# A change to a kernel

A Trainium2 kernel in raw Bass. Each change is traced through the code before it is run; then its result is given, and at the end why.

## The inputs

From the reference program:

~~~python
kernel_name = 'mk_seq_postln_d2_jaxref_r8_99eb1a'
~~~

The reference program's inputs, by name, type and shape:

~~~text
L0_attn_x: float32 [2, 1024, 128]
L0_attn_Wq: float32 [512, 128]
L0_attn_Wk: float32 [512, 128]
L0_attn_Wv: float32 [1024, 128]
L0_attn_Wg: float32 [1024, 128]
L0_attn_Wo: float32 [128, 1024]
L0_attn_gn_weight: float32 [1024]
L0_attn_gn_bias: float32 [1024]
L0_ffn_norm1_w: float32 [128]
L0_ffn_norm2_w: float32 [128]
L0_ffn_Wq: float32 [128, 128]
L0_ffn_Wdkv: float32 [64, 128]
L0_ffn_Wuk: float32 [128, 64]
L0_ffn_Wuv: float32 [128, 64]
L0_ffn_Wo: float32 [128, 128]
L0_ffn_ln_g: float32 [64]
L0_ffn_ln_b: float32 [64]
L0_ffn_gate_w: float32 [4, 128]
L0_ffn_gate_b: float32 [4]
L0_ffn_W1: float32 [4, 512, 128]
L0_ffn_b1: float32 [4, 512]
L0_ffn_W2: float32 [4, 128, 512]
L0_ffn_b2: float32 [4, 128]
L1_attn_Wq: float32 [128, 128]
L1_attn_bq: float32 [128]
L1_attn_Wk: float32 [128, 128]
L1_attn_bk: float32 [128]
L1_attn_Wv: float32 [128, 128]
L1_attn_bv: float32 [128]
L1_attn_Wo: float32 [128, 128]
L1_ffn_weight: float32 [128, 128]
~~~

## The kernel

This version passes the check below. Parts that the changes do not touch are left out, as marked.

~~~python
from contextlib import ExitStack
from itertools import accumulate
import concourse.bass as bass
from concourse import mybir
import numpy as np
F32 = mybir.dt.float32
BF16 = mybir.dt.bfloat16
I32 = mybir.dt.int32
U32 = mybir.dt.uint32
ALU = mybir.AluOpType
ACT = mybir.ActivationFunctionType
AX = mybir.AxisListType
P = 128
B, T = 2, 1024
NT = T // P
NTILE = B * NT
RH, RD, RV = 8, 64, 128
AH, AD = 16, 8
HG = 4
NG = AH // HG
NS = 3
VROWS, VW = 32, AD + 1
KV = 64
NE, HID = 4, 512
EM = HID // P
PARTS = 3
HALF = 64
Q_OF, K_OF = (0, 0, 0, 1, 1, 1, 2), (0, 1, 2, 0, 1, 2, 0)
NPROD = len(Q_OF)
SROWS = NPROD * AD
MROWS = SROWS + PARTS
EROWS = MROWS + 2
RSQRT_SEED = float(0x5F3759DF)
MASKED = -1e30
NEG = -1e9
QSCALE = AD ** -0.5
C = 512
QT = C // P
MAXIMA = HG * QT
O_LAG, N_LAG, Y_LAG = 2, 4, 6
SORTED = NT + NE - 1
W1S = 4
PROBS = 3
def as_bf16(a):
    u = np.ascontiguousarray(a, dtype=np.float32).view(np.uint32)
    half = ((u + 0x7FFF + ((u >> 16) & 1)) >> 16).astype(np.uint16)
    return np.ascontiguousarray(half).view(np.float32)
def constants():
# ... lines 49 to 77 left out
    c["c_kcos"] = np.tile(cos8, (AH, 1)).astype(f)
    c["c_ksin"] = np.tile(sin8, (AH, 1)).astype(f)
# ... lines 80 to 106 left out
def swap_halves(w):
    return w.reshape(AH, 2, AD // 2, -1)[:, ::-1].reshape(AH * AD, -1)
# ... lines 109 to 143 left out
class Arena:
    def __init__(self, tensor, words):
        self.tensor, self.words, self.at, self.most = tensor, words, 0, 0
    def tile(self, *shape, dtype=F32, rows=P):
# ... lines 148 to 153 left out
        if dtype != F32:
            a = a.bitcast(dtype)
        if len(shape) == 1:
            return a
        names = " ".join("abcde"[:len(shape)])
        sizes = {k: s for k, s in zip("abcde", shape)}
        return a.rearrange(f"p ({names}) -> p {names}", **sizes)
def build(nc, d, out, phases=5):
    ctx = ExitStack()
    with ctx:
        words = 52000
        A = Arena(ctx.enter_context(nc.sbuf_tensor("arena", [P, words], F32)), words)
        PS = ctx.enter_context(nc.psum_tensor("banks", [P, 8, 512], F32))
        def sem(name):
            return ctx.enter_context(nc.semaphore(name))
        def bank(b):
            return PS[:, b, :]
        def pair(q):
            return PS[:, 2 * q:2 * q + 2, :].rearrange("p b n -> p (b n)")
        q_dram = nc.dram_tensor("q_products", [2, B, P, NPROD, T], BF16, kind="Internal").ap()
        k_dram = nc.dram_tensor("k_products", [2, B, P, NPROD, T], BF16, kind="Internal").ap()
        xs_dram = [nc.dram_tensor(f"sorted_rows_{b}", [SORTED * P, P + 1], F32, kind="Internal").ap() for b in range(B)]
        ys_dram = [nc.dram_tensor(f"expert_rows_{b}", [T + SORTED * P, P], F32, kind="Internal").ap() for b in range(B)]
        X = A.tile(NTILE, P)
        ident = A.tile(P)
        masks = A.tile(12, P, dtype=BF16)
        identb = masks[:, 9, :]
        stats = A.tile(NTILE, 6)
        mv = A.tile(NTILE, 2)
        newt = A.tile(2, 16)
        rstd = A.tile(16)
        epst = A.tile(2)
        sq = A.tile(P)
        xss, xrr, shift = A.tile(NTILE), A.tile(NTILE), A.tile(NTILE)
        U = A.tile(NTILE, P)
        common_end = A.at
        wqk, wv, wg = A.tile(2 * RH * RD), A.tile(RH * RV), A.tile(RH * RV)
        wo = A.tile(RH, P)
        gn = A.tile(2, RH)
        decay, gchunk = A.tile(RH * P), A.tile(4 * P)
        rcos, rsin = A.tile(NT, RD // 2), A.tile(NT, RD // 2)
        gq, gk = A.tile(RH), A.tile(RH)
        stacks_at = A.at
        XT = A.tile(NTILE, P)
        rc, rs = A.tile(2 * RH * RD), A.tile(2 * RH * RD)
        rot = [A.tile(2 * RH * RD) for _ in range(2)]
        outputs_at = A.at
        qd = [A.tile(RH * RD) for _ in range(2)]
        kd = [A.tile(RH * RD) for _ in range(2)]
        qkT = A.tile(8, P)
        vv = [A.tile(RH, P) for _ in range(2)]
        sm = A.tile(RH, P)
        state = [A.tile(4 * P) for _ in range(2)]
        stdec = A.tile(4 * P)
        oc = [A.tile(RH, P) for _ in range(2)]
        wmean, gvar, grs, gnt = A.tile(RH), A.tile(RH), A.tile(RH), A.tile(2, RH)
        osq = A.tile(RH, P)
        on = A.tile(RH, P)
        sig = A.tile(RH, P)
        ga = A.tile(RH, P)
        uu = A.tile(RH, P)
        retention_end = A.at
        V = A.tile(B, NT, AH, VW)
        mx = [A.tile(2, MAXIMA) for _ in range(2)]
        nm1, nm2 = A.tile(P, rows=MAXIMA), A.tile(P, rows=MAXIMA)
        nmp = [A.tile(PARTS, P, dtype=BF16, rows=MAXIMA) for _ in range(2)]
        pick_at = A.at
        kq = [[A.tile(C) for _ in range(2)] for _ in range(2)]
        hn_at = A.at
        rem = [[A.tile(C) for _ in range(2)] for _ in range(2)]
        parts = [[A.tile(PARTS, C, dtype=BF16) for _ in range(2)] for _ in range(2)]
        lst, lmv = A.tile(QT, 6), [A.tile(QT, 2) for _ in range(2)]
        lvar, lrs, ltmp = ([A.tile(QT) for _ in range(2)] for _ in range(3))
        latent_at = A.at
        wq2, wuk2 = A.tile(2, P), A.tile(2, P, rows=KV)
        wdkv, wuv = A.tile(KV), A.tile(P, rows=KV)
        norms, lnp = A.tile(2), A.tile(2, rows=KV)
        latent_end = A.at
        wout, token, bqs = A.tile(P), A.tile(NT), A.tile(1)
        table_at = A.at
        tab_cos, tab_sin = A.tile(T), A.tile(T)
        group_at = A.at
        hn_, hT = [A.tile(QT, P) for _ in range(2)], [A.tile(C) for _ in range(2)]
        lat, latT = [A.tile(QT, KV) for _ in range(2)], [A.tile(C, rows=KV) for _ in range(2)]
        raw = [[A.tile(C) for _ in range(2)] for _ in range(2)]
        group_end = A.at
        A.at = common_end
        Pr = [A.tile(HG, C) for _ in range(PROBS)]
        assert A.at <= stacks_at
        A.at = stacks_at
        slots = [(A.tile(2, 2, C, dtype=BF16), A.tile(2, T, dtype=BF16)) for _ in range(NS)]
        Qs, Ks = zip(*slots[1:], slots[0])
        assert A.at <= outputs_at
        A.at = outputs_at
        tw, twp, twn = A.tile(P), A.tile(P), A.tile(P)
        tsum, tsc, thalf = A.tile(1), A.tile(1), A.tile(1)
        ones = A.tile(P)
        t_xT = A.tile(NTILE, P)
        osb = A.tile(2, 512)
        rden = A.tile(NT // 2, HG)
        On = A.tile(NT, P)
        OT = A.tile(T)
        h2T, yg = A.tile(T), A.tile(NT, P)
        b2, w2 = A.tile(NE * P), A.tile(NE * EM, P)
        assert A.at <= retention_end
        A.at = table_at
        w1 = [A.tile(HID) for _ in range(W1S)]
        assert A.at <= group_at
        A.at = group_at
        xs, hsT, hid = A.tile(SORTED, P + 1), A.tile(SORTED * P), [A.tile(HID) for _ in range(2)]
        hn = A.tile(NT, P + 1)
        assert A.at <= group_end
        A.at = latent_at
        wqkv, bqk, bv = A.tile(3, P), A.tile(2), A.tile(P)
        gate, enorm = A.tile(NE), A.tile(2)
        assert A.at <= latent_end
        A.at = pick_at
        b1, gateb, steps = A.tile(NE * EM), A.tile(NE), A.tile(NT + SORTED + 1)
        logit, hot, top, left = A.tile(NT, NE), A.tile(NT, NE), A.tile(NT), A.tile(NT)
        hotb = A.tile(NT + 1, NE, dtype=BF16)
        rank, over, need, start = A.tile(NT, NE), A.tile(NE, NT), A.tile(NE), A.tile(NE)
        slot_f, slot_i = A.tile(NT), A.tile(NT, dtype=U32)
        past, whose = A.tile(SORTED + 1, NE - 1), A.tile(SORTED + 1)
        A.at += -A.at % 4
        whose_i = A.tile(2, SORTED + 1, dtype=I32)
        b1_of, pick1 = A.tile(SORTED + 1, EM), A.tile(SORTED + 1, EM)
        assert A.at <= hn_at
        hT1 = [OT[:, c * C:(c + 1) * C] for c in range(2)]
        load = {k: sem("load_" + k) for k in ("x_first", "wqk", "x", "qk", "rest", "gv", "wo", "mask")}
        dve_step, pool_step, act_step = sem("dve_step"), sem("pool_step"), sem("act_step")
        xT_done, xT_copied = sem("xT_done"), sem("xT_copied")
        qk_done, rot_muls, rot_ready = sem("qk_done"), sem("rot_muls"), sem("rot_ready")
        k_rotated, k_first, idle_ready = sem("k_rotated"), sem("k_first"), sem("idle_ready")
        v_done, v_copied = sem("v_done"), sem("v_copied")
# ... lines 288 to 292 left out
        o_rstd, o_normed = sem("o_rstd"), sem("o_normed")
        g_done, g_silu = sem("g_done"), sem("g_silu")
        onT_done, onT_affine, u_ready = sem("onT_done"), sem("onT_affine"), sem("u_ready")
        y_done, y_added = sem("y_done"), sem("y_added")
        ln_rstd, ln_done = sem("ln_rstd"), sem("ln_done")
        stored = sem("stored")
# ... lines 299 to 303 left out
        lat_statted, lat_rooted, lat_ready = sem("lat_statted"), sem("lat_rooted"), sem("lat_ready")
        use_full, use_emptied = sem("bank7_full"), sem("bank7_emptied")
        part_stored = [[sem(f"{w}_parts_stored_{c}") for c in range(2)] for w in "qk"]
        PART_DMAS = (3, 3)
# ... lines 308 to 310 left out
        def chain(eng, s):
            def link(ins):
                counts[s.name] = counts.get(s.name, 0) + 1
                ins.then_inc(s, 1)
                eng.wait_ge(s, counts[s.name])
            return link
        def rsqrt(eng, link, y, v, tmp):
            link(eng.tensor_scalar(y.bitcast(I32), v.bitcast(I32), -0.5, RSQRT_SEED, ALU.mult, ALU.add))
            for k in range(3):
                link(eng.scalar_tensor_tensor(out=tmp, in0=y, scalar=-0.5, in1=y, op0=ALU.mult, op1=ALU.mult))
                link(eng.tensor_tensor(tmp, tmp, v, ALU.mult))
                ins = eng.scalar_tensor_tensor(out=y, in0=tmp, scalar=1.5, in1=y, op0=ALU.add, op1=ALU.mult)
                if k < 2:
                    link(ins)
            return ins
        def root_of(eng, link, y, v, tmp):
            link(eng.tensor_tensor(y, v, epst[:, 1:2].to_broadcast(list(v.shape)), ALU.pow))
            link(eng.tensor_tensor(tmp, y, y, ALU.mult))
            link(eng.tensor_tensor(tmp, tmp, v, ALU.mult))
            link(eng.tensor_scalar(tmp, tmp, -0.5, 1.5, ALU.mult, ALU.add))
            return eng.tensor_tensor(y, y, tmp, ALU.mult)
        def heads(a, n=RH):
            return a.rearrange("p (h v) -> p h v", h=n)
        def spread(a, n, w):
            return a.unsqueeze(2).to_broadcast([P, n, w])
        def statistics(v_, link, lo, hi):
            for i in range(lo, hi):
                ins = v_.bn_stats(stats[:, i, :], X[:, i, :])
            link(ins)
            for i in range(lo, hi):
                ins = v_.bn_aggr(mv[:, i, :], stats[:, i, :])
            link(ins)
        def parted(eng, kind, m):
            if m >= 0:
                eng.wait_ge(pj[kind], m + 1)
        def ready(e, s, n):
            if n >= 1:
                e.wait_ge(s, n)
        def stored_wait(eng, w, i):
            if i >= 2:
                eng.wait_ge(part_stored[w][i % 2], 16 * PART_DMAS[w] * (i // 2))
        def first_of(m):
            return NT - 1 + QT * m
        USES = {(first_of(m) + i // 2, i % 2): (kind, m) for m in range(2)
                for i, kind in enumerate("T A Q S L K KS V".split())}
        USE = {at: i for i, at in enumerate(sorted(USES))}
        def norm1_rooted(link, m):
            g_ = nc.gpsimd
            t = slice(QT * m, QT * (m + 1))
            link(g_.tensor_tensor(xss[:, t], newt[:, 1, t], newt[:, 1, t], ALU.mult))
            link(g_.tensor_tensor(xss[:, t], xss[:, t], mv[:, t, 1], ALU.mult))
            link(g_.tensor_scalar(xss[:, t], xss[:, t], 1e-6, None, ALU.add))
            return root_of(g_, link, xrr[:, t], xss[:, t], newt[:, 0, t])
        def norm1_scaled(m):
            for i in range(QT * m, QT * (m + 1)):
                ins = nc.vector.tensor_scalar(X[:, i, :], X[:, i, :], mv[:, i, 0:1], newt[:, 1, i:i + 1],
                                              ALU.subtract, ALU.mult)
            return ins
        def norm1_made(m):
            for i in range(QT * m, QT * (m + 1)):
                ins = nc.scalar.activation(hn_[m % 2][:, i % QT, :], X[:, i, :], ACT.Copy, scale=xrr[:, i:i + 1])
            return ins
        def latents_rooted(link, m):
            g_, c = nc.gpsimd, m % 2
            link(g_.tensor_scalar(lvar[c], lmv[c][:, :, 1], 1e-5, None, ALU.add))
            return root_of(g_, link, lrs[c], lvar[c], ltmp[c])
        def rotated(link, w, m):
            g_ = nc.gpsimd
            cols = slice(m % 2 * C, (m % 2 + 1) * C)
            link(g_.tensor_tensor(raw[w][0], raw[w][0], tab_cos[:, cols], ALU.mult))
            link(g_.tensor_tensor(raw[w][1], raw[w][1], tab_sin[:, cols], ALU.mult))
            return g_.tensor_tensor(kq[w][m % 2], raw[w][0], raw[w][1], ALU.add)
        def latents_statted(link, m):
            v_, c = nc.vector, m % 2
            for t in range(QT):
                ins = v_.bn_stats(lst[:, t, :], lat[c][:, t, :])
            link(ins)
            for t in range(QT):
                ins = v_.bn_aggr(lmv[c][:, t, :], lst[:, t, :])
            return ins
        def latents_scaled(m):
            c = m % 2
            for t in range(QT):
                ins = nc.vector.tensor_scalar(lat[c][:, t, :], lat[c][:, t, :], lmv[c][:, t, 0:1], lrs[c][:, t:t + 1],
                                              ALU.subtract, ALU.mult)
            return ins
        def gate_product(pe, i):
            for s in range(RH):
                ins = nc.tensor.matmul(bank(s // 4)[:, (s % 4) * P:(s % 4 + 1) * P],
                                       wg[:, s * P:(s + 1) * P], XT[:, i, :], start=True, stop=True)
            ins.then_inc(g_done, 1)
        def project_out(pe, i):
            pe.wait_ge(u_ready, i + 1)
            ready(pe, y_added, i)
            ready(pe, use_emptied, sum(at <= (i + 2, 1) for at in USES))
            for s in range(RH):
                ins = nc.tensor.matmul(bank(7)[:, 0:P], uu[:, s, :], wo[:, s, :],
                                       start=(s == 0), stop=(s == RH - 1))
            ins.then_inc(y_done, 1)
        def turn_normed(pe, i):
            pe.wait_ge(o_normed, i + 1)
            pe.wait_ge(sc_masked, min(i + 2, NTILE))
            for s in range(RH):
                ins = nc.tensor.transpose(bank(4 + s // 4)[:, (s % 4) * P:(s % 4 + 1) * P], on[:, s, :], ident)
            ins.then_inc(onT_done, 1)
        def keep_output(act, i):
            act.wait_ge(o_done, i + 1)
            ready(act, o_normed, i - 1)
            nc.scalar.activation(oc[i % 2].rearrange("p s t -> p (s t)"), pair(1), ACT.Copy).then_inc(o_kept, 1)
            act.wait_ge(o_kept, i + 1)
            ready(act, var_summed, i)
            nc.scalar.activation(osq, oc[i % 2], ACT.Square).then_inc(o_squared, 1)
        def affine(act, i):
            act.wait_ge(onT_done, i + 1)
            ready(act, u_ready, i)
            for s in range(RH):
                ins = nc.scalar.activation(ga[:, s, :], bank(4 + s // 4)[:, (s % 4) * P:(s % 4 + 1) * P],
                                           ACT.Identity, scale=gn[:, 0, s:s + 1], bias=gn[:, 1, s:s + 1])
            ins.then_inc(onT_affine, 1)
        def open_gate(act, i):
            act.wait_ge(g_done, i + 1)
            ready(act, u_ready, i)
            nc.scalar.activation(sig.rearrange("p s t -> p (s t)"), pair(0), ACT.Silu).then_inc(g_silu, 1)
        def sum_squares(dve, i):
            dve.wait_ge(o_squared, i + 1)
            ready(dve, o_rstd, i)
            nc.vector.tensor_reduce(gvar, osq, AX.X, ALU.add).then_inc(var_summed, 1)
        def gated(dve, i):
            dve.wait_ge(onT_affine, i + 1)
            dve.wait_ge(g_silu, i + 1)
            ready(dve, y_done, i)
            nc.vector.tensor_tensor(uu, ga, sig, ALU.mult).then_inc(u_ready, 1)
        def normalise(dve, i):
            dve.wait_ge(o_rstd, i + 1)
            ready(dve, onT_done, i)
            nc.vector.tensor_tensor(on, oc[i % 2], spread(grs, RH, P), ALU.mult).then_inc(o_normed, 1)
        def add_output(dve, link, i):
            v_ = nc.vector
            dve.wait_ge(y_done, i + 1)
            v_.tensor_tensor(X[:, i, :], bank(7)[:, 0:P], X[:, i, :], ALU.add).then_inc(y_added, 1)
            dve.wait_ge(y_added, i + 1)
            link(v_.bn_stats(stats[:, i, :], X[:, i, :]))
            link(v_.bn_aggr(mv[:, i, :], stats[:, i, :]))
        def group_root(pool, link, i):
            g_ = nc.gpsimd
            pool.wait_ge(var_summed, i + 1)
            link(g_.tensor_scalar(gvar, gvar, 1.0 / RV, 1e-5, ALU.mult, ALU.add))
            ready(pool, o_normed, i)
            root_of(g_, link, grs, gvar, gnt[:, 0, :]).then_inc(o_rstd, 1)
        def part0(w, m):
            return nc.scalar.activation(parts[w][m % 2][:, 0, :], kq[w][m % 2], ACT.Copy)
        def remainder(e_, w, m):
            return e_.tensor_tensor(rem[w][m % 2], kq[w][m % 2], parts[w][m % 2][:, 0, :], ALU.subtract)
        def part1(w, m):
            return nc.scalar.activation(parts[w][m % 2][:, 1, :], rem[w][m % 2], ACT.Copy)
        def part2(e_, w, m):
            return e_.tensor_tensor(parts[w][m % 2][:, 2, :], rem[w][m % 2], parts[w][m % 2][:, 1, :], ALU.subtract)
        block = ctx.enter_context(nc.Block())
        @block.sync
        def _(sp):
            sp.dma_start(ident, d["c_ident"]).then_inc(load["x_first"], 16)
            x_in = d["x"].rearrange("(n p) d -> p n d", p=P)
            sp.dma_start(X[:, 0:4, :], x_in[:, 0:4, :]).then_inc(load["x_first"], 16)
            sp.dma_start(wqk, d["r_wqk"]).then_inc(load["wqk"], 16)
            sp.dma_start(rcos, d["c_rcos"]).then_inc(load["qk"], 16)
            sp.dma_start(rsin, d["c_rsin"]).then_inc(load["qk"], 16)
            sp.dma_start(gq, d["c_gq"]).then_inc(load["qk"], 16)
            sp.dma_start(gk, d["c_gk"]).then_inc(load["qk"], 16)
            sp.dma_start(X[:, 4:, :], x_in[:, 4:, :]).then_inc(load["x"], 16)
            sp.dma_start(wv, d["r_wv"]).then_inc(load["gv"], 16)
            sp.dma_start(wg, d["r_wg"]).then_inc(load["gv"], 16)
            sp.dma_start(decay, d["c_decay"].rearrange("p s t -> p (s t)")).then_inc(load["rest"], 16)
            sp.dma_start(gchunk, d["c_gchunk"].rearrange("p s t -> p (s t)")).then_inc(load["rest"], 16)
            sp.dma_start(wo, d["r_wo"]).then_inc(load["wo"], 16)
            sp.dma_start(gn, d["r_gn"]).then_inc(load["wo"], 16)
            sp.dma_start(masks.rearrange("p m q -> p (m q)").bitcast(F32), d["c_mask"].rearrange("p m q -> p (m q)")) \
              .then_inc(load["mask"], 16)
            for t, name in ((tab_cos, "c_kcos"), (tab_sin, "c_ksin"), (wq2, "k_wq"), (wdkv, "k_wdkv"),
                            (wuk2, "k_wuk"), (wuv, "k_wuv"), (wout, "k_wo"), (norms, "k_norm"), (lnp, "k_ln"),
# ... lines 490 to 494 left out
        def _(pe):
            def turn_x(q):
                for k in range(4):
                    i = 4 * q + k
                    ins = nc.tensor.transpose(bank(2 + q)[:, k * P:(k + 1) * P], X[:, i, :], ident)
                ins.then_inc(xT_done, 1)
            def use_bank7(n, slot):
                if (n, slot) not in USES:
                    return
                kind, m = USES[n, slot]
                i, c, bk = USE[n, slot], m % 2, bank(7)
                if i == 0:
                    pe.wait_ge(load2, 160)
                pe.wait_ge(qkT_copied, n + 1)
                ready(pe, use_emptied, i)
                if kind == "T":
                    pe.wait_ge(n1_made, m + 1)
                    for t in range(QT):
                        ins = nc.tensor.transpose(bk[:, t * P:(t + 1) * P], hn_[c][:, t, :], ident)
                elif kind == "A":
                    for t in range(QT):
                        ins = nc.tensor.matmul(bk[:, t * KV:(t + 1) * KV], hT[c][:, t * P:(t + 1) * P], wdkv,
                                               start=True, stop=True)
                elif kind in ("Q", "S"):
                    ins = nc.tensor.matmul(bk, wq2[:, "QS".index(kind), :], hT[c], start=True, stop=True)
                elif kind == "L":
                    pe.wait_ge(lat_ready, m + 1)
                    for t in range(QT):
                        ins = nc.tensor.transpose(bk[0:KV, t * P:(t + 1) * P], lat[c][:, t, :], ident)
                elif kind in ("K", "KS"):
                    ins = nc.tensor.matmul(bk, wuk2[:, ("K", "KS").index(kind), :], latT[c], start=True, stop=True)
                else:
                    for t in range(QT):
                        ins = nc.tensor.matmul(bk[:, t * P:(t + 1) * P], latT[c][:, t * P:(t + 1) * P], wuv,
                                               start=True, stop=True)
                ins.then_inc(use_full, 1)
            def project_qk(n):
                for c in range(2):
                    ins = nc.tensor.matmul(bank(c), XT[:, n, :], wqk[:, c * 512:(c + 1) * 512], start=True, stop=True)
                ins.then_inc(qk_done, 1)
            def idle(n):
                for _ in range(n):
                    nc.tensor.matmul(bank(7)[:, 0:P], uu[:, 0, :], uu[:, 1, :], start=True, stop=True)
            pe.wait_ge(idle_ready, 1)
            idle(6)
            pe.wait_ge(load["x_first"], 32)
            turn_x(0)
            idle(2)
            pe.wait_ge(load["wqk"], 16)
            pe.wait_ge(xT_copied, 1)
            for n in range(-1, NTILE):
                this = 0 <= n < NTILE
                first, last = n % NT == 0, n % NT == NT - 1
                if n == 0:
                    idle(6)
                    pe.wait_ge(rot_muls, 1)
                    project_qk(1)
                    pe.wait_ge(k_rotated, 1)
                if this:
                    pe.wait_ge(rot_ready, n + 1)
                    ready(pe, y_added, n - 2)
                    ready(pe, state_ready, n)
                    for p4 in range(4):
                        nc.tensor.transpose(bank(6)[:, p4 * P:(p4 + 1) * P], qd[n % 2][:, p4 * P:(p4 + 1) * P], ident)
                    for p4 in range(4):
                        ins = nc.tensor.transpose(bank(7)[:, p4 * P:(p4 + 1) * P],
                                                  rot[n % 2][:, 512 + p4 * P:512 + (p4 + 1) * P], ident)
                    ins.then_inc(qkT_done, 1)
                if n + 1 < NTILE and n != 0:
                    ready(pe, g_silu, n - 1)
                    project_qk(n + 1)
                if n == -1:
                    pe.wait_ge(load["x"], 16)
                    for q in range(1, 4):
                        turn_x(q)
                    pe.wait_ge(xT_copied, 4)
                if this:
                    if n == 0:
                        pe.wait_ge(wv_centred, 1)
                    ready(pe, o_kept, n)
# ... lines 575 to 577 left out
                    ins.then_inc(v_done, 1)
                    use_bank7(n, 0)
                    pe.wait_ge(qkT_copied, n + 1)
                    ready(pe, onT_affine, n - 1)
# ... lines 582 to 587 left out
                    pe.wait_ge(v_copied, n + 1)
                    ready(pe, state_ready, n)
                    if not first:
                        for p4 in range(4):
                            for par in range(2):
                                rows = slice(par * RD, (par + 1) * RD)
                                nc.tensor.matmul(bank(2 + par)[:, p4 * P:(p4 + 1) * P], qkT[rows, p4, :],
                                                 state[(n - 1) % 2][rows, p4 * P:(p4 + 1) * P],
                                                 start=(p4 == 0), stop=False, skip_group_check=True)
                i = n - 1
                if 0 <= i < NTILE:
                    if n == 1:
                        pe.wait_ge(load["gv"], 32)
                    if n + 1 < NTILE:
                        pe.wait_ge(rot_muls, n + 2)
                    else:
                        pe.wait_ge(g_silu, i)
                    gate_product(pe, i)
                use_bank7(n, 1)
                if this:
                    if last:
                        nc.tensor.matmul(bank(6)[:, 0:P], ident, ident, start=True, stop=True).then_inc(delta_done, 1)
                    else:
                        if n == 0:
                            pe.wait_ge(k_first, 1)
                        for p4 in range(4):
                            for par in range(2):
                                ins = nc.tensor.matmul(
                                    PS[par * RD:(par + 1) * RD, 6, p4 * P:(p4 + 1) * P],
                                    kd[n % 2][:, (2 * p4 + par) * RD:(2 * p4 + par + 1) * RD],
                                    vv[n % 2][:, 4 * par + p4, :], start=True, stop=True)
                        ins.then_inc(delta_done, 1)
                if this:
                    pe.wait_ge(sc_masked, n + 1)
                    for s in range(RH):
                        ins = nc.tensor.matmul(bank(2 + s // 4)[:, (s % 4) * P:(s % 4 + 1) * P], sm[:, s, :],
                                               vv[n % 2][:, s, :], start=first, stop=True, skip_group_check=not first)
                    ins.then_inc(o_done, 1)
                if n >= 1:
                    turn_normed(pe, n - 1)
                if n >= 2:
                    project_out(pe, n - 2)
        @block.vector
        def _(dve):
            v_ = nc.vector
            link = chain(dve, dve_step)
            dve.wait_ge(load["qk"], 64)
            for n in range(-1, NTILE):
                this = 0 <= n < NTILE
                if n >= 1:
                    sum_squares(dve, n - 1)
                if n + 1 < NTILE:
# ... lines 640 to 648 left out
                    v_.scalar_tensor_tensor(out=rs4[:, :, 0, :], in0=qk4[:, :, 1, :], scalar=-1.0, in1=sinb,
                                            op0=ALU.mult, op1=ALU.mult)
                    v_.tensor_tensor(rs4[:, :, 1, :], qk4[:, :, 0, :], sinb, ALU.mult).then_inc(rot_muls, 1)
                    dve.wait_ge(rot_muls, n + 2)
                    ready(dve, qkT_done, n)
                    v_.tensor_tensor(rot[(n + 1) % 2][:, 512:1024], rc[:, 512:1024], rs[:, 512:1024],
                                     ALU.add).then_inc(k_rotated, 1)
                if n == -1:
                    dve.wait_ge(k_rotated, 1)
                    v_.tensor_tensor(heads(kd[0]), heads(rot[0][:, 512:1024]), spread(gk, RH, RD), ALU.mult) \
                      .then_inc(k_first, 1)
                    dve.wait_ge(load["gv"], 32)
                    link(v_.tensor_reduce(wmean, heads(wv), AX.X, ALU.add))
                    link(v_.tensor_scalar(wmean, wmean, 1.0 / RV, None, ALU.mult))
# ... lines 663 to 665 left out
                if this:
                    if n == 0:
                        dve.wait_ge(load["rest"], 32)
                    dve.wait_ge(sc_done, n + 1)
                    ready(dve, o_done, n)
# ... lines 671 to 688 left out
                for m in range(3):
# ... lines 690 to 697 left out
                    if n == at:
                        pos = USE[at, 1]
                        dve.wait_ge(use_emptied, pos + 1)
                        latents_statted(link, m).then_inc(lat_statted, 1)
                        dve.wait_ge(lat_statted, m + 1)
# ... lines 703 to 713 left out
        def _(pool):
            g_ = nc.gpsimd
            link = chain(pool, pool_step)
            g_.memset(uu[:, 0:2, :], 0.0).then_inc(idle_ready, 1)
            link(g_.memset(epst[:, 1:2], -0.5))
            link(g_.memset(V[:, :, :, :, AD:VW].rearrange("p b t h e -> p (b t h) e"), 1.0))
            pool.wait_ge(load["qk"], 64)
            for n in range(-1, NTILE):
                if 0 <= n < NTILE:
                    if n == 0:
                        pool.wait_ge(load["rest"], 32)
                    ready(pool, state_ready, n)
                    if n % NT:
# ... lines 727 to 738 left out
                if n + 1 < NTILE:
                    m = n + 1
                    pool.wait_ge(rot_muls, m + 1)
                    ready(pool, qkT_done, m - 1)
                    link(g_.tensor_tensor(rot[m % 2][:, 0:512], rc[:, 0:512], rs[:, 0:512], ALU.add))
# ... lines 744 to 749 left out
                for m in range(2):
                    at = first_of(m)
                    if n == at + 2:
                        if m == 0:
                            pool.wait_ge(load2, 160)
                        pool.wait_ge(use_emptied, USE[at + 1, 1] + 1)
                        rotated(link, 0, m).then_inc(pj["q_full"], 1)
                    if n == at + 3:
                        pool.wait_ge(use_emptied, USE[at + 3, 0] + 1)
                        rotated(link, 1, m).then_inc(pj["k_full"], 1)
        @block.scalar
        def _(act):
# ... lines 762 to 767 left out
            def empty_bank7(n, slot):
                if (n, slot) not in USES:
                    return
                kind, m = USES[n, slot]
                i, c, bk = USE[n, slot], m % 2, bank(7)
                if i == 0:
# ... lines 774 to 786 left out
                    ins = s_.activation(raw[1][("K", "KS").index(kind)], bk, ACT.Copy)
                else:
                    ins = s_.activation(V[:, 0, QT * c:QT * (c + 1), :, 0:AD].rearrange("p t h e -> p (t h) e"),
                                        bk.rearrange("p (x e) -> p x e", e=AD), ACT.Copy)
                ins.then_inc(use_emptied, 1)
            act.wait_ge(load["wo"], 32)
            for n in range(NTILE):
                if n >= 1:
                    keep_output(act, n - 1)
                if n < NTILE:
                    act.wait_ge(qkT_done, n + 1)
                    ready(act, o_done, n)
                    s_.activation(qkT.rearrange("p s t -> p (s t)"), pair(3), ACT.Copy).then_inc(qkT_copied, 1)
                if n >= 2:
                    affine(act, n - 2)
                if n < NTILE:
                    act.wait_ge(v_done, n + 1)
                    ready(act, o_done, n - 1)
                    s_.activation(vv[n % 2].rearrange("p s t -> p (s t)"), pair(1), ACT.Copy).then_inc(v_copied, 1)
                empty_bank7(n, 0)
                for m in range(2):
                    at = first_of(m)
                    if n == at + 3:
                        parted(act, "q_full", m)
# ... lines 811 to 844 left out
        GROUPS = [range(4 * g, min(4 * g + 4, SORTED)) for g in range((SORTED + 3) // 4)]
        e_sorted = [sem(f"e_sorted_{b}") for b in range(B)]
        xs_loaded = [[sem(f"sorted_loaded_{b}_{g}") for g in range(len(GROUPS))] for b in range(B)]
        ys_put = [sem(f"expert_rows_put_{b}") for b in range(B)]
        ys_back = [sem(f"expert_rows_back_{h}") for h in range(2)]
        x_summed, x_statted, x_rooted, x1_ready = (sem("x_" + k) for k in ("summed", "statted", "rooted", "scaled"))
        BLOCKS = 2 * B * NG
        MS = 2 * BLOCKS
        BANKS = 4
        S_BANK, SCORES, AV_BANK = 4, 3, 7
        STACK_DMAS, LATE_DMAS = 4, 2
        LOAD_AT = {7: (0, 3), 10: (1, 4), 11: (9, 12)}
        LEADS, AHEAD = (12, 12), 8
        def tiles(m):
            return QT if m < BLOCKS and m % 2 == 0 else NT
        def first_unit(m):
            return sum(tiles(k) for k in range(m))
        us = [(m, j) for m in range(MS) for j in range(tiles(m))]
        NU = len(us)
        CROSS = first_unit(BLOCKS)
        def maxima_of(m, j):
            c = m % 2
            if m < BLOCKS:
                return (QT * (c + 1) - 1 - j % QT, c if j // QT == c else 0)
            return QT * c + j // 2, j % 2
        def queries(m, kt):
            c = m % 2
            return (c * C if m >= BLOCKS else max(kt * P, c * C)), (c + 1) * C
        def narrow(m, kt):
            lo, hi = queries(m, kt)
            return hi - lo <= C // 2
        def narrow_scan(m, j):
            qt, kc = maxima_of(m, j)
            return m < BLOCKS and kc == m % 2 and qt % QT < QT // 2
        score_use, exps_of = {}, []
        for s, (m, kt) in enumerate(us):
            for x in range(HG // 2):
                if x == 0 or not narrow(m, kt):
                    score_use[s, x] = len(exps_of)
                    each = 2 if narrow(m, kt) else 1
                    exps_of += [HG * s + 2 * x + each, HG * s + 2 * x + 2 * each]
        def scanned(u):
            if u < AHEAD:
                return u - AHEAD
            if u < 2 * LEADS[0] - AHEAD:
                return (u - AHEAD) // 2
            if u < CROSS:
                return u - LEADS[0]
            if u < CROSS + NT:
                return CROSS - 7 + (u - CROSS) // 2
            return max(u - LEADS[1], CROSS - 7 + NT // 2)
        def experts_of(b):
# ... lines 897 to 900 left out
            at = [(-7, ("square", (b, 0))), (-6, ("square", (b, 1))), (0, ("square", (b, 2))), (1, ("square", (b, 3))),
                  (1, ("norm", b)), (4, ("H", (b, 0))), (4, ("H", (b, 1))), (5, ("G", b)),
                  (7, ("C", b)), (7, ("sort", b)), (8, ("steer", b)), (9, ("bias", b)), (9, ("base", b))]
            at += [(tile - 1 + max(0, 4 * g // pace - (pace == 4)), ("x", (b, g))) for g in range(len(GROUPS))]
            for i in range(SORTED + 1):
                step = tile + min(i, SORTED - 1) // pace
                at += [(step, ("h", (b, i)))] * (i < SORTED) + [(step, ("y", (b, i - 1)))] * (i > 0)
                at += [(step + 1, ("put", (b, i - 1)))] * (i > 0)
            at += [(end, ("sum", b)), (end + 1, ("stat", (b, 0))), (end + 2 - near, ("stat", (b, 1))),
                   (end + 2 - near, ("root", b))]
            for c, k in enumerate((one, two)):
# ... lines 912 to 929 left out
        def order():
# ... lines 931 to 952 left out
            for step, e in ((-13, ("ones", 0)), (-12, ("L", 0)), (-11, ("L", 1)), (-11, ("Ls", 0)), (-10, ("W", 0)), (-9, ("Ls", 1)), (-9, ("T", 0)),
                            (-8, ("T", 1)), (-8, ("P", 0)), (-8, ("R", 0)), (-7, ("P", 1)), (-6, ("R", 1)), (-5, ("Rs", 0)),
                            (-4, ("L", 2)), (-4, ("Rs", 1)), (-2, ("Ls", 2)), (-1, ("Ta", 2)), (-1, ("P", 2)), (-1, ("R", 2))):
                after.setdefault(NU + step, []).append(e)
            assert max(map(len, scans.values())) <= HG // 2
            seq = []
            for s in range(min(after), NU + 1):
                pairs = [("A", (u, x)) for u in scans.get(s, []) for x in range(1 if narrow_scan(*us[u]) else 2)]
                for x in range(2):
                    if (s, x) in score_use:
                        seq.append(("S", (s, x)))
                    seq += pairs[(x * len(pairs) + 1) // 2:((x + 1) * len(pairs) + 1) // 2]
                    if -6 <= s < 0:
                        seq.append(("warm", 2))
# ... lines 967 to 974 left out
        RINGED = "A M O N Y W T Ta P H G C x h y D k q v T0 Q QS lat KL K KS V0".split()
        BY_ACT, BY_BOTH = "M H x k q Ta T0 Q QS lat KL K KS V0".split(), "h"
# ... lines 977 to 979 left out
        home, before = [], []
        held = [None] * BANKS
        for r in range(len(ring)):
            age = [-1 if u is None else u for u in held]
            if wide[r]:
# ... lines 985 to 998 left out
        def emptied(eng, items):
            of_dve = [by_dve[r] for r in items if ring[r][0] not in BY_ACT]
            of_act = [by_act[r] for r in items if ring[r][0] in BY_ACT or ring[r][0] in BY_BOTH]
            if of_dve:
                eng.wait_ge(ring_dve, max(of_dve))
            if of_act:
                eng.wait_ge(ring_act, max(of_act))
        def taken(eng, kind, k):
            emptied(eng, [place[kind, k]])
        def scored(m):
            return HG * first_unit(m + 1)
        def rows_of(b, i):
            return slice(i * P, (i + 1) * P)
        def attention():
            def ring_bank(r):
                return home[r]
# ... lines 1015 to 1053 left out
                def load_picks_of(b):
                    sp.dma_start(gateb, d["e_gateb"].to_broadcast([P, NE])).then_inc(load_picks, 16)
                    sp.dma_start(steps, d["c_steps"].to_broadcast([P, NT + SORTED + 1])).then_inc(load_picks, 16)
                    sp.dma_start(b1, d["e_b1"]).then_inc(load_picks, 16)
                def load_sorted(b):
                    sp.wait_ge(e_sorted[b], 16 * NT)
                    if b:
                        sp.wait_ge(ys_put[b - 1], 16 * SORTED)
                    rows = xs_dram[b].rearrange("(i p) o -> p i o", p=P)
                    for g, tiles_ in enumerate(GROUPS):
                        t = slice(tiles_[0], tiles_[-1] + 1)
                        sp.dma_start(xs[:, t, :], rows[:, t, :]).then_inc(xs_loaded[b][g], 16)
                def load_steer(b):
                    sp.wait_ge(e_steered, b + 1)
                    _, values = nc.values_load_multi_w_load_instructions(
                        whose_i[0:1, 0, :], (mybir.EngineType.SP,), min_val=0, max_val=(NE - 1) * HID,
                        skip_runtime_bounds_check_because="a count of at most 3 of 3 comparisons, times 512")
                    return values
                def load_w1(b, i, steer):
                    z = b * SORTED + i
                    if z >= W1S:
                        sp.wait_ge(ring_full, place["h", divmod(z - W1S, SORTED)] + 1)
                    sp.dma_start(w1[z % W1S], d["e_w1"][:, bass.ds(steer[i], HID)]).then_inc(load_w1s[z % W1S], 16)
                def fetch_rows(b):
                    sp.wait_ge(ys_put[b], 16 * SORTED)
                    sp.wait_ge(x_summed, 2 * b)
                    rows = ys_dram[b][0:T].rearrange("(t p) o -> p t o", p=P)
                    for c in range(2):
                        t = slice(QT * c, QT * (c + 1))
                        sp.dma_start(yg[:, t, :], rows[:, t, :]).then_inc(ys_back[c], 16)
                def load_all(n):
                    load_stack(n, 0)
                    load_stack(n, 1)
                def route(b, paced):
                    steer = load_steer(b)
                    load_sorted(b)
                    for i in range(W1S):
                        sp.wait_ge(score_done, HG * (paced + i // 2))
                        load_w1(b, i, steer)
                    for i in range(W1S, SORTED):
                        load_w1(b, i, steer)
# ... lines 1095 to 1138 left out
            def _(pool):
                g_ = nc.gpsimd
                link = chain(pool, pool_step)
                for kind, k in order():
# ... lines 1143 to 1195 left out
                    elif kind == "put":
                        b, i = k
                        taken(pool, "y", k)
                        g_.indirect_dma_start(ys_dram[b], bass.IndirectOffsetOnAxis(xs[:, i, P:].bitcast(U32), 0),
                                              xs[:, i, 0:P], None).then_inc(ys_put[b], 16)
                    elif kind == "sum":
                        for c in range(2):
                            t = slice(k * NT + QT * c, k * NT + QT * (c + 1))
# ... lines 1204 to 1243 left out
            def _(pe):
                pe.wait_ge(load["mask"], 16)
                def warm(bk, n):
                    for _ in range(n):
                        nc.tensor.matmul(bk, identb, masks[:, 4:8, :].rearrange("p m q -> p (m q)"), start=True, stop=True)
                steer = [None] * B
                why = "a count of at most 3 of 3 comparisons, times 512"
                for kind, k in order():
                    if kind in RINGED:
                        r = place[kind, k]
                        bk = bank(ring_bank(r))
                        emptied(pe, before[r])
                        for q in (q for q, u in opened.items() if u == r):
                            pe.wait_ge(o_kept if q >= 2 else g_silu, NTILE)
                    if kind == "D16a":
                        pe.wait_ge(g_silu, k)
                        gate_product(pe, k)
                    elif kind == "D16b":
                        project_out(pe, k - 1)
                    elif kind == "warm":
                        warm(bank(6), k)
                    elif kind == "D16c":
                        turn_normed(pe, k)
                    elif kind == "D17a":
                        project_out(pe, k)
                    elif kind == "A":
# ... lines 1270 to 1508 left out
            def _(act):
                link = chain(act, act_step)
                s_ = nc.scalar
                for kind, k in order():
                    if kind == "D16a":
                        keep_output(act, k)
                    elif kind == "D16b":
                        affine(act, k - 1)
                        open_gate(act, k)
                    elif kind == "D17a":
                        affine(act, k)
                    elif kind == "S":
                        s, x = k
# ... lines 1522 to 1605 left out
                    elif kind == "x":
                        b, g = k
                        r = place[kind, k]
                        act.wait_ge(ring_full, r + 1)
                        w = len(GROUPS[g]) * P
                        s_.activation(hsT[:, g * C:g * C + w], bank(ring_bank(r))[:, 0:w], ACT.Copy,
                                      scale=enorm[:, 1:2]).then_inc(ring_act, 1)
# ... lines 1613 to 1660 left out
                def shifted(lo, hi):
                    return v_.scalar_tensor_tensor(out=shift[:, lo:hi], in0=mv[:, lo:hi, 0], scalar=-1.0,
                                                   in1=newt[:, 1, lo:hi], op0=ALU.mult, op1=ALU.mult)
                def scaled(kind, k):
                    lo, hi = k * QT, (k + 1) * QT
                    if k >= B:
                        shifted(lo + QT // 2, hi).then_inc(x2_shift if kind[0] == "L" else t_shift, 1)
                    for i in range(lo, lo + QT // 2 if k >= B or kind[0] == "R" else hi):
                        ins = v_.tensor_scalar(X[:, i, :], X[:, i, :], mv[:, i, 0:1], newt[:, 1, i:i + 1],
                                               ALU.subtract, ALU.mult)
                    ins.then_inc(x2_ready if kind[0] == "L" else t_normed, 1)
# ... lines 1672 to 1863 left out
        def load_ones(sp, k):
            for r in range(2):
                k_rows = Ks[k][HALF * r + SROWS:HALF * r + EROWS].rearrange("p x t -> p (x t)").bitcast(F32)
                q_rows = Qs[k][HALF * r + MROWS:HALF * r + EROWS].rearrange("p c x t -> p (c x t)").bitcast(F32)
                sp.dma_start(k_rows, d["c_krows"]).then_inc(ones_loaded[k], 16)
                sp.dma_start(q_rows, d["c_qrows"]).then_inc(ones_loaded[k], 16)
        def finish():
            @block.sync
            def _(sp):
                rows = out.rearrange("(n p) d -> p n d", p=P)
                for q in range(NTILE // QT):
                    t = slice(q * QT, (q + 1) * QT)
                    sp.wait_ge(t_normed, q + 1)
                    if q < B:
                        sp.wait_ge(t_odd, q + 1)
                    else:
                        sp.wait_ge(t_late, q - B + 1)
                    sp.dma_start(rows[:, t, :], X[:, t, :]).then_inc(stored, 16)
                sp.wait_ge(stored, 16 * NTILE // QT)
# ... lines 1883 to 1885 left out
_OUT = (B, T, P)
def kernel(**inputs):
    import concourse.bacc as _bacc
    from concourse.bass_utils import run_bass_kernel_spmd as _run
    nc = _bacc.Bacc("TRN2", target_bir_lowering=False, num_devices=1)
    arrays = layout(inputs)
    d = {k: nc.dram_tensor(k, v.shape, mybir.dt.from_np(v.dtype), kind="ExternalInput").ap()
         for k, v in arrays.items()}
    out = nc.dram_tensor("out", (B * T, P), F32, kind="ExternalOutput").ap()
    build(nc, d, out)
    r = _run(nc, [arrays], core_ids=[0])
    return r.results[0]["out"].reshape(_OUT)
~~~

## The check

Each version is built for the chip and then run in the instruction-level simulator with its race detector on. The run must end, and the outputs must be finite and agree with the reference within bounds. A version can fail by a data race, a semaphore race, a deadlock, NaN or inf, wrong values, a read of memory that it has not written, or a refusal by the build. The simulator fills memory that was never written with NaN and refuses most reads of bytes that still belong to an earlier tile.

## Change 1, to the kernel above

~~~diff
--- before.py
+++ after.py
@@ -399,12 +399,17 @@
                 ins = nc.tensor.matmul(bank(s // 4)[:, (s % 4) * P:(s % 4 + 1) * P],
                                        wg[:, s * P:(s + 1) * P], XT[:, i, :], start=True, stop=True)
             ins.then_inc(g_done, 1)
+        def y_bank(i):
+            return 0 if i < NTILE - 2 else 7
         def project_out(pe, i):
             pe.wait_ge(u_ready, i + 1)
-            ready(pe, y_added, i)
-            ready(pe, use_emptied, sum(at <= (i + 2, 1) for at in USES))
+            if i < NTILE - 2:
+                pe.wait_ge(g_silu, i + 2)
+            else:
+                ready(pe, y_added, i)
+                ready(pe, use_emptied, len(USES))
             for s in range(RH):
-                ins = nc.tensor.matmul(bank(7)[:, 0:P], uu[:, s, :], wo[:, s, :],
+                ins = nc.tensor.matmul(bank(y_bank(i))[:, 0:P], uu[:, s, :], wo[:, s, :],
                                        start=(s == 0), stop=(s == RH - 1))
             ins.then_inc(y_done, 1)
         def turn_normed(pe, i):
@@ -447,7 +452,7 @@
         def add_output(dve, link, i):
             v_ = nc.vector
             dve.wait_ge(y_done, i + 1)
-            v_.tensor_tensor(X[:, i, :], bank(7)[:, 0:P], X[:, i, :], ALU.add).then_inc(y_added, 1)
+            v_.tensor_tensor(X[:, i, :], bank(y_bank(i))[:, 0:P], X[:, i, :], ALU.add).then_inc(y_added, 1)
             dve.wait_ge(y_added, i + 1)
             link(v_.bn_stats(stats[:, i, :], X[:, i, :]))
             link(v_.bn_aggr(mv[:, i, :], stats[:, i, :]))
@@ -552,7 +557,7 @@
                     pe.wait_ge(k_rotated, 1)
                 if this:
                     pe.wait_ge(rot_ready, n + 1)
-                    ready(pe, y_added, n - 2)
+                    ready(pe, use_emptied, sum(at <= (n - 1, 1) for at in USES))
                     ready(pe, state_ready, n)
                     for p4 in range(4):
                         nc.tensor.transpose(bank(6)[:, p4 * P:(p4 + 1) * P], qd[n % 2][:, p4 * P:(p4 + 1) * P], ident)
@@ -562,6 +567,7 @@
                     ins.then_inc(qkT_done, 1)
                 if n + 1 < NTILE and n != 0:
                     ready(pe, g_silu, n - 1)
+                    ready(pe, y_added, n - 2)
                     project_qk(n + 1)
                 if n == -1:
                     pe.wait_ge(load["x"], 16)
@@ -793,12 +799,12 @@
             for n in range(NTILE):
                 if n >= 1:
                     keep_output(act, n - 1)
+                if n >= 2:
+                    affine(act, n - 2)
                 if n < NTILE:
                     act.wait_ge(qkT_done, n + 1)
                     ready(act, o_done, n)
                     s_.activation(qkT.rearrange("p s t -> p (s t)"), pair(3), ACT.Copy).then_inc(qkT_copied, 1)
-                if n >= 2:
-                    affine(act, n - 2)
                 if n < NTILE:
                     act.wait_ge(v_done, n + 1)
                     ready(act, o_done, n - 1)
@@ -1257,6 +1263,7 @@
                             pe.wait_ge(o_kept if q >= 2 else g_silu, NTILE)
                     if kind == "D16a":
                         pe.wait_ge(g_silu, k)
+                        pe.wait_ge(y_added, k - 1)
                         gate_product(pe, k)
                     elif kind == "D16b":
                         project_out(pe, k - 1)
~~~

### Trace

1. The diff, hunk by hunk.
 - `y_bank(i)` is new: bank 0 for i = 0..13, bank 7 for i = 14, 15.
 - `project_out`: for i < 14 the waits on `y_added` i and `use_emptied` give way to `g_silu` >= i+2. For 14 and 15 it waits on `y_added` i and `use_emptied` 16.
 - `add_output` reads `bank(y_bank(i))`.
 - The q/k transposes (banks 6, 7): `y_added` n-2 becomes `use_emptied` up to (n-1, 1).
 - `project_qk(n+1)` (banks 0, 1): `y_added` n-2 is waited here, inside `if n + 1 < NTILE and n != 0`.
 - ScalarE: `affine(n-2)` moves ahead of the `qkT` copy.
 - Tail, `D16a`: PE also waits on `y_added` k-1.

2. Operand legality. The new output is `bank(0)[:, 0:P]`, 128 fp32 columns (512 B) in one bank, a legal TensorE target. VectorE may read one tensor from PSUM, and the other input `X` is in SBUF. `start=(s == 0)` clears the written bits of bank 0 only; no partial sum is open there, because `project_qk` and `gate_product` use start=True and stop=True on every matmul. No space is added.

3. Bank 7 after Y leaves it. Could the transposes at n overwrite data still being read? The earlier tenant is `use_bank7(n-1, 1)` or the K transposes of n-1. `USES` covers n = 7..14, both slots. At n = 8 the wait is 2, covering (7,0) and (7,1); at n = 15 it is 16. The K transposes of n-1 were covered by `pe.wait_ge(qkT_copied, n + 1)` in the previous trip. Closed by these two waits.

4. Bank 7 for i = 14 and 15. `project_out(14)` follows `qkT_copied` 16 from n = 15, and waits for all 16 bank-7 uses. `project_out(15)` waits on `y_added` 15. `y_added` 14 covers an earlier Y that lies in bank 0. Closed.

5. ScalarE order. `affine(n-2)` needs `onT_done` n-1, from `turn_normed(n-2)` at the end of PE trip n-1, and `u_ready` n-2. At n = 2 it needs `onT_done` 1, made by PE trip 1. Neither needs the `qkT_copied` that now comes later. No cycle arises from the move.

6. Could the wait on `g_silu` i+2 hang? In PE trip n, i = n-2, so the value is n, meaning `open_gate(n-1)`. Its inputs are `g_done` n from `gate_product(n-1)` earlier in the same trip, and `u_ready` n-1. `gated(n-2)` needs `onT_affine` n-1, `g_silu` n-1 and `y_done` n-2, all produced by earlier work. The main-loop placement of `open_gate` is left out. The tail only opens gate 15, while `gate_product(14)` belongs to n = 15. The visible waits show no cycle.

7. A first trip with Y: n = 2. `project_qk(3)` fills banks 0, 1, VectorE consumes them, `rot_muls` 4 lets `gate_product(1)` write, and `g_silu` 2 lets `project_out(0)` write bank 0. At n = 3, `project_qk(4)` waits on `y_added` 1, so `add_output(0)` has read bank 0. Ordered.

8. Middle trip, n = 9. `y_added` 7 (add_output(6)) precedes `project_qk(10)`; `rot_muls` 11 precedes `gate_product(8)`; `g_silu` 9 precedes `project_out(7)`. Every bank 0 tenant is released.

9. Last trip, n = 15. `n + 1 < NTILE` is 16 < 16, false. Both `project_qk` and the new `ready(pe, y_added, n - 2)` are skipped. Bank 0 holds Y(12), written by `project_out(12)` at the end of trip 14. The next write to bank 0 is `gate_product(14)`, reached through the else branch `pe.wait_ge(g_silu, i)` with i = 14. Does anything before it imply `y_added` 13, i.e. `add_output(12)` having read the bank?

10. The waits between the two, one by one.
 - `g_silu` 14 is `open_gate(13)`. It needs `u_ready` 13, `gated(12)`, which precedes `project_out(12)` itself. No cover.
 - `rot_ready` 16 belongs to the rotation of tile 15, issued a trip ahead. Its VectorE `rot_muls` 16 occurs early in trip 14.
 - `use_emptied` 16: the last use is (14, 1), before `project_out(12)` on PE, and it is emptied by ScalarE.
 - `o_kept` 15 needs `o_done` 15 and `o_normed` 13.
 - `qkT_copied` 16 and `v_copied` 16 are ScalarE copies after `affine(13)`, which needs `onT_done` 14 and `u_ready` 13. The square in `keep_output(14)` needs `var_summed` 14.
 - `onT_affine` 14 is the same `affine(13)`.
 None follows `add_output(12)` by printed lines.

11. `state_ready` 15 remains. Its VectorE position relative to `add_output(12)` is in left-out lines. In PE trip 14 the delta matmuls (`delta_done` 15) come before `turn_normed(13)` and `project_out(12)`, so the state update can become ready before Y(12) exists. It gives no printed guarantee. The old `ready(pe, y_added, n - 2)` ran at n = 15 too with value 13, but at that time Y was in bank 7.

12. The conflict is therefore a TensorE write by `gate_product(14)` to bank 0 columns 0..127 against the VectorE read in `add_output(12)`. The Trainium skill's PSUM page says any two engines in one bank and quadrant at once collide, and the hardware does not arbitrate. Same bytes, all four quadrants.

13. Is `project_out(13)` at n = 15 exposed as well? It waits on `u_ready` 14, `gated(13)`. The old wait forced `add_output(12)` before trip 15's transposes, and the program order of `gated(13)` after `add_output(12)` on VectorE is likely. This one appears covered, later than the gate write.

14. Tail. `gate_product(15)` waits on `g_silu` 15 and `y_added` 14, so `add_output(13)` has read bank 0. Ring uses of banks 0 and 1 come after `g_silu` 16, hence after that. Closed by the added `pe.wait_ge(y_added, k - 1)`. The same release is missing one gate earlier.

15. Forecast: no hang, stale operand or value fault follows from the printed lines. The gap is at n = 15, where `gate_product(14)` may overwrite Y(12) without a wait on `y_added` 13. A data race on PSUM bank 0 is expected, unless the unseen `state_ready` increment follows `add_output` on VectorE.

Verdict before the run: it fails with a data race (chance of passing: 30 in 100).

### Result

The version failed with a data race.

~~~text
PsumBankConflict: PSUM bank conflict (core 0): PE WRITE(banks) and the earlier DVE READ(banks) both use PSUM bank 0, partitions 0-31, and nothing orders them: the earlier instruction is DVE instruction #249 and engine PE is only synchronized with DVE instructions through #248.
Prior Instruction I-2012 : DVE TensorTensor wait:S[y_done]>=13 out=[dt.float32@arena_set+1536:[[52000, 128], [1, 128]]] in=[dt.float32@banks_set:[[4096, 128], [1, 128]], dt.float32@arena_set+1536:[[52000, 128], [1, 128]]] op=AluOpType.add  update:S[y_added]++1
Current Instruction I-1415 :  PE Matmult wait:S[g_silu]>=14 out=[dt.float32@banks_set:[[4096, 128], [1, 128]]] in=[dt.float32@arena_set+13314:[[52000, 128], [1, 128]], dt.float32@arena_set+7394:[[52000, 128], [1, 128]]] start_tensor_calc=True stop_tensor_calc=True tile_size=(128, 128) tile_position=(0, 0) 
~~~

## Trying a fix

Step 9 named this gap and step 12 its conflict. DVE #249, I-2012, waits `y_done` >= 13 and reads arena offset 1536 = 12 * 128: it is `add_output(12)`. PE I-1415 waits `g_silu` >= 14: it is `gate_product(14)`. PE is synchronized only through #248, so the branch needs `y_added` 13.

~~~diff
--- before.py
+++ after.py
@@ -609,4 +609,5 @@
                     else:
                         pe.wait_ge(g_silu, i)
+                        pe.wait_ge(y_added, i - 1)
                     gate_product(pe, i)
                 use_bank7(n, 1)
~~~

At n = 15, i - 1 = 13, so `gate_product(14)` starts after `add_output(12)` has read bank 0. The kernel before the change waited for the same count earlier in that trip, so a hang is unlikely. Trips up to 14 have the wait before `project_qk`, and `D16a` waits for 14. The remaining risk is a fault in the left-out lines of the tail, or an order that the old wait before the transposes also supplied. Chance of passing: 86 in 100.

The patched version passed the check.

The run confirms that the wait for `y_added` 13 orders the gate behind the read, with no hang or second fault in the check; the patched version was not run on a chip. The patch cures the fault and keeps Y in bank 0. Moving `ready(pe, y_added, n - 2)` out of its `if` would also cover n = 15, untested.

## Why change 1 failed

The Trainium skill's PSUM page gives the deciding rule: accesses of two engines to one bank and quadrant must be ordered. The chip does not arbitrate. If they overlap, it raises `PSUM_COLLISION`, and the colliding read mostly gets wrong data. A gate write before the read destroys Y(12), so a run on a chip could give wrong values. Before the change, Y lay in bank 7, apart from the gate product in bank 0. The change put both in bank 0 and moved the wait for `y_added` n-2 into a branch that n = 15 skips.

The trace in hindsight. Steps 9, 10 and 12 decided it, and they hold. Step 11 left open whether `state_ready` 15 follows `add_output(12)`. The message settles that no wait of PE reached that read. Step 13 rested on VectorE order in left-out lines for `project_out(13)`, and the failing run does not settle it. In the patched version, `y_added` 13 is waited before both the gate and that write. Step 6 relied on the unseen main-loop place of `open_gate`. The patched version keeps that bank 0 scheme and finished without a hang.

To carry over. When a result moves to another PSUM bank and its release wait moves into a conditional block, trace by hand each trip that skips the block, here n = 0 and the last. Check that each later writer of that bank, here `gate_product` in the else branch, is still ordered behind the read, by a wait for the reader's semaphore or by another wait that implies it.
